# A change to a kernel

A Trainium2 kernel in raw Bass. Each change is traced through the code before it is run; then its result is given, and at the end why.

## The inputs

From the reference program:

~~~python
kernel_name = 'mk_flamingo_gated_d1_seqx_r8_a998d9'
~~~

The reference program's inputs, by name, type and shape:

~~~text
x: float32 [4, 256, 256]
ctx_1024: float32 [4, 256, 128]
g_xattn: float32 [1]
g_ffn: float32 [1]
L0_xattn_in_proj_w: float32 [256, 128]
L0_xattn_conv_w: float32 [256, 4]
L0_xattn_conv_b: float32 [256]
L0_xattn_x_proj_w: float32 [40, 256]
L0_xattn_dt_proj_w: float32 [256, 8]
L0_xattn_dt_proj_b: float32 [256]
L0_xattn_A_log: float32 [256, 16]
L0_xattn_D: float32 [256]
L0_ffn_gate_w: float32 [256, 8]
L0_ffn_w0: float32 [8, 256, 512]
L0_ffn_w1: float32 [8, 256, 512]
L0_ffn_wo: float32 [8, 512, 256]
L0_ffn_decoder_segment_ids: int32 [4, 256]
L0_ffn_decoder_positions: int32 [4, 256]
~~~

## The kernel

This version passes the check below. Parts that the changes do not touch are left out, as marked.

~~~python
from contextlib import ExitStack
import numpy as np
import concourse.bass as bass
from concourse import mybir
F32 = mybir.dt.float32
F32R = mybir.dt.float32r
I32 = mybir.dt.int32
U32 = mybir.dt.uint32
ALU = mybir.AluOpType
ACT = mybir.ActivationFunctionType
AX_X = mybir.AxisListType.X
P = 128
B, L, DX = 4, 256, 256
DM, DI, DS, DC, DR = 128, 256, 16, 4, 8
E, MH, TOPK = 8, 512, 2
TOK = B * L
NBLK = TOK // P
NQ = 2
QB = B // NQ
QT = QB * L
QBLK = QT // P
# ... lines 22 to 25 left out
TURN_X_AT, X_OUT_AT, BASE_AT, BASE_OUT_AT = (17, 29), (22, 34), (23, 35), (28, 40)
ADD_X_AT, ADD_GZ_AT, X2_OUT_AT = ((41, 42), (56, 57)), (43, 44), 49
ROUTER_AT, LOGITS_AT, STATS_AT, RSTD_AT, ROOT_AT = 50, 53, (50, 51, 52), 55, 54
# ... lines 29 to 35 left out
COLS = SLOTS + SLOTS % 2
BC_HI, BC_LO = 32, 64
RING = 4
C_RING = 4
def build(nc, x, ctx_1024, g_xattn, g_ffn, in_proj_w, conv_w, conv_b, x_proj_w, dt_proj_w, dt_proj_b,
          A_log, D, gate_w, w0, w1, wo, out):
    stack = ExitStack()
    with stack:
        def sb(name, shape, dt=F32):
            return stack.enter_context(nc.sbuf_tensor(name, shape, dt))
        def sem(name):
            return stack.enter_context(nc.semaphore(name))
# ... lines 48 to 57 left out
        ctx_sb = early_part(NBLK * DM).rearrange("p (t d) -> p t d", t=NBLK)
        ctxT = early_part(B * (L + DC - 1)).rearrange("p (b l) -> p b l", b=B)
        tapw = early_part(2 * DC * DM).rearrange("p (h k d) -> p h k d", h=2, k=DC)
        tapwT = early_part(2 * DC * P).rearrange("p (h k e) -> p h k e", h=2, k=DC)
        sp_relu, sp_ln, sp_rest = ([early_part(QT) for h in range(2)] for _ in range(3))
# ... lines 63 to 65 left out
        inw = early_part(2 * DM).rearrange("p (h d) -> p h d", h=2)
# ... lines 67 to 71 left out
        xT = sb("xT", [P, 2, QT])
# ... lines 73 to 75 left out
        zs = in_WO(2).rearrange("p e k n -> p (e k n)").rearrange("p (t d) -> p t d", t=NBLK)
        C_rep = in_WO(3).rearrange("p e k n -> p (e k n)").rearrange("p (r t) -> p r t", r=C_RING)
        sel = sb("sel", [P, 2 * DS], F32R)
        at_dA = nc.sbuf_base
        dA = sb("dA", [P, 2, QT])
        at_states = nc.sbuf_base
        states = sb("states", [P, RING, QT])
        at_hC = nc.sbuf_base
        hC = sb("hC", [P, 2, QT])
        at_u = nc.sbuf_base
# ... lines 86 to 91 stand in the diff
        before = sb("before", [P, P])
        Aneg = sb("Aneg", [P, 2, DS])
        xprojT = sb("xprojT", [P, 2, BC_LO + 2 * DS])
# ... lines 95 to 103 stand in the diff
        mv = sb("mv", [P, 2, NBLK, 2])
        vare = sb("vare", [P, 2, NBLK])
        std = sb("std", [P, 2, NBLK])
        rstd = sb("rstd", [P, 2, NBLK])
        nmr = sb("nmr", [P, NBLK])
        gate_sb = sb("gate_sb", [P, 2, E])
        lg = sb("lg", [P, QT])
        xproj_sb = lg[0:DR + 2 * DS, 0:DX]
        diag_D = lg[:, DX:2 * DX].rearrange("p (h e) -> p h e", h=2)
        ended = lg[:, 0:SLOTS * E].rearrange("p (s e) -> p s e", e=E)
        gc, gc_gz = sb("gc", [P, 2, E]), sb("gc_gz", [P, 2, E])
        base = sb("base", [P, NBLK, E])
# ... lines 116 to 120 left out
        result_id = sb("result_id", [P, NQ, TOPK, QBLK])
# ... lines 122 to 154 left out
        sp_exp = [dA[:, h, :] for h in range(2)] + [tapwT[:, h, :, :].rearrange("p k e -> p (k e)") for h in range(2)]
        delta, du = ([t[:, q, h, :] for q in range(NQ) for h in range(2)] for t in (delta_sb, du_sb))
# ... lines 157 to 162 left out
        w_hi, w_lo = (overlay(name, [P, NQ * TOPK * QBLK], at_dA + (6 + i) * 512) for i, name in enumerate(("w_hi", "w_lo")))
        slot_id = overlay("slot_id", [P, NQ * TOPK * QBLK, COLS], at_hC + 2 * DX * 4)
        xT_hi_t = overlay("xT_hi", [P, 2, 2, P], at_states + QT * 4)
        xT_lo_t = overlay("xT_lo", [P, 2, 2, P], at_states)
        hidT_hi, hidT_lo = (overlay(n, [P, 4, P], at_states + b * QT * 4) for n, b in (("hidT_hi", 2), ("hidT_lo", 3)))
        WO_hi, WO_lo = (overlay(n, [P, 4, DX], at_u + b * 4 * DX * 4) for n, b in (("WO_hi", 0), ("WO_lo", 1)))
        xT_hi, xT_lo = ([t[:, i, :, :] for i in range(2)] for t in (xT_hi_t, xT_lo_t))
# ... lines 170 to 176 stand in the diff
        PZ = [stack.enter_context(nc.psum_tensor(f"PZ{i}", [P, 512], F32)) for i in range(2)]
# ... lines 178 to 185 stand in the diff
        XD = [bank[i][0:BC_LO + 2 * DS, :] for i in (4, 5)]
        DRAW = [bank[i] for i in (6, 7, 6, 7)]
        DEC, BCR = bank[0:2], bank[2:4]
# ... lines 189 to 195 stand in the diff
        tanh_ok, stats_ok, std_ok, rstd_ok, zs_ok = map(sem, ("tanh_ok", "stats_ok", "std_ok", "rstd_ok", "zs_ok"))
        inwT_ps_ok, inwT_ok, xi_ps = map(sem, ("inwT_ps_ok", "inwT_ok", "xi_ps"))
        taps_ok = [sem("taps_ok0"), sem("taps_ok1")]
        conv_ps, u_ok, xd_ps, dt_ok, bc_hi, bc_lo, draw_ps, abs_ok, relu_ok, sp_exp_ok, sp_ln_ok, one_plus, rest_ok, base_ok = map(
            sem, ("conv_ps", "u_ok", "xd_ps", "dt_ok", "bc_hi", "bc_lo", "draw_ps", "abs_ok", "relu_ok", "sp_exp_ok", "sp_ln_ok",
                  "one_plus", "rest_ok", "base_ok"))
        delta_ok, du_ok = sem("delta_ok"), sem("du_ok")
        dec_clear, b_ps, c_ps, c_ok = sem("dec_clear"), sem("b_ps"), sem("c_ps"), sem("c_ok")
        diag_ok, gz_ok, x2_ps, logits_ok = sem("diag_ok"), sem("gz_ok"), sem("x2_ps"), sem("logits_ok")
        exp_done, dbu_done, scan_done, hc_done, y_done = map(sem, ("exp_done", "dbu_done", "scan_done", "hc_done", "y_done"))
        row_f_ok = sem("row_f_ok")
        x_stored, row_hot_ok, slot_id_ok, table_ps, y_at_ok, x_at_ok = map(
            sem, ("x_stored", "row_hot_ok", "slot_id_ok", "table_ps", "y_at_ok", "x_at_ok"))
        x2_ok, stats2_ok, std2_ok, rstd2_ok, xn_ok, logit_ps = map(
            sem, ("x2_ok", "stats2_ok", "std2_ok", "rstd2_ok", "xn_ok", "logit_ps"))
        gc_ok, xT_turned, xT_kept, base_ps, base_kept = map(
            sem, ("gc_ok", "xT_turned", "xT_kept", "base_ps", "base_kept"))
        route, mask_ok, rank_ps, egap_ok, slots_ok = map(
            sem, ("route", "mask_ok", "rank_ps", "egap_ok", "slots_ok"))
# ... lines 215 to 221 stand in the diff
                  "y_ps", "y_sb"))
        y_out = [sem("y_out0"), sem("y_out1")]
        slot_hot_ok, wts_ok, slot_w_ok, w_at_ps, w_at_ok = map(sem, ("slot_hot_ok", "wts_ok", "slot_w_ok", "w_at_ps", "w_at_ok"))
        stored = sem("stored")
# ... lines 226 to 235 left out
        def rows_hot(eng, q):
            n = TOPK * QBLK
            rf = row_f[:, q, :, :].rearrange("p k t -> p (k t)").rearrange("p (n o) -> p n o", o=1).to_broadcast((P, n, P))
            ri = iota_row[:, :].rearrange("p (o r) -> p o r", o=1).to_broadcast((P, n, P))
            eng.wait_ge(row_f_ok, 1)
# ... lines 241 to 268 stand in the diff
            store_rows(0)
            sp.wait_ge(exp_done, NT)
            sp.wait_ge(dbu_done, NT)
            load_WO(0)
            load_WO(1)
            sp.wait_ge(hc_done, NT)
            load_WO(3)
            sp.wait_ge(x2_ps, NQ * QB)
# ... lines 277 to 281 left out
        def _(pool):
            pool.memset(ident[:, :], 0.0).then_inc(consts, 1)
            pool.wait_ge(consts, 1)
            pool.affine_select(out=ident[:, :], in_=ident[:, :], compare_op=ALU.not_equal, fill=1.0, base=0,
                               pattern=[[-1, P]], channel_multiplier=1).then_inc(consts, 1)
# ... lines 287 to 290 left out
            pool.memset(before[:, :], 1.0).then_inc(consts, 1)
            pool.memset(carry[:, :, :], 1.0).then_inc(consts, 1)
            pool.wait_ge(consts, 6)
            pool.affine_select(out=before[:, :], in_=before[:, :], compare_op=ALU.is_gt, fill=0.0, base=0,
                               pattern=[[1, P]], channel_multiplier=-1).then_inc(consts, 1)
            pool.memset(carry[:, :, 0:1], 0.0).then_inc(consts, 1)
            for tab, pattern in ((iota_e, [[0, QBLK], [1, E]]), (iota_c, [[0, 1], [1, COLS]]), (iota_k, [[0, E], [P, NBLK]]),
                                 (iota_s, [[1, SLOTS], [0, E]])):
                pool.iota(tab[:, :, :], pattern=pattern, base=0, channel_multiplier=0,
# ... lines 300 to 309 stand in the diff
                pool.tensor_tensor(sp_rest[c], sp_relu[c], sp_rest[c], ALU.subtract).then_inc(base_ok, 1)
            def lower(i):
                pool.wait_ge(W_hi_ok, i + 1)
                pool.tensor_tensor(lo_part(i), whole_part(i), hi_part(i), ALU.subtract).then_inc(W_lo_pool, 1)
            def times_C(at, end):
                for n in range(at, end):
                    pair = n // 2
                    pool.wait_ge(c_ok, pair + 1)
                    pool.wait_ge(scan_done, n + 1)
                    if n >= 2:
                        pool.wait_ge(y_done, n - 1)
# ... lines 321 to 328 stand in the diff
            softplus_base(3)
            times_C(11, NT)
            for i in range(len(SPLIT_AT), POOL_SPLITS):
                lower(i)
            pool.wait_ge(x_stored, 16 * NQ)
# ... lines 334 to 341 left out
            pool.wait_ge(stored, 16 * NQ)
            for s in range(SLOTS):
# ... lines 344 to 347 left out
                pool.wait_ge(y_sb, s + 1)
                pool.indirect_dma_start(out=out, out_offset=bass.IndirectOffsetOnAxis(ap=y_at[:, s:s + 1], axis=0),
# ... lines 350 to 370 stand in the diff
                act.wait_ge(rstd2_ok, 2 * (blocks[-1] // QBLK + 1))
                for i in blocks:
                    act.activation(xn[:, i, :], xs[:, i, :], ACT.Identity, bias=nmr[:, i:i + 1],
                                   scale=rstd[:, 1, i:i + 1]).then_inc(xn_ok, 1)
            def x2_out(q):
                for r in range(QB):
                    b = q * QB + r
                    act.wait_ge(x2_ps, b + 1)
                    act.activation(xs[:, 2 * b:2 * b + 2, :].rearrange("p t d -> p (t d)"), PZ[r][:, :], ACT.Copy).then_inc(x2_ok, 1)
            def x_out(q):
                for k in range(2):
# ... lines 382 to 384 left out
                    act.activation(xT[:, k, :], PZ[k][:, :], ACT.Copy).then_inc(xT_kept, 1)
            def base_out(q):
                act.wait_ge(base_ps, q + 1)
                act.activation(base[:, q * QBLK:(q + 1) * QBLK, :].rearrange("p t e -> p (t e)"), PZ[0][:, 0:QBLK * E], ACT.Copy).then_inc(base_kept, 1)
            def upper(i):
# ... lines 390 to 401 stand in the diff
            act.wait_ge(std_ok, 1)
# ... lines 403 to 423 stand in the diff
                act.activation(DRAW[c], sp_exp[c], ACT.Identity, bias=1.0).then_inc(one_plus, 1)
            def exponent(c):
                act.wait_ge(abs_ok, c + 1)
                act.activation(sp_exp[c], sp_exp[c], ACT.Exp, scale=-1.0).then_inc(sp_exp_ok, 1)
            def logarithm(c):
                act.wait_ge(sp_exp_ok, c + 1)
                if c >= 2:
# ... lines 431 to 437 stand in the diff
                for n in range(at, end):
                    q, pair, h = n // (2 * DS), n // 2, n % 2
# ... lines 440 to 452 left out
                    if h == 0:
# ... lines 454 to 456 left out
                        act.activation(C_rep[:, pair % C_RING, :], BCR[(pair + 1) % 2], ACT.Copy).then_inc(c_ok, 1)
                    act.wait_ge(delta_ok, 2 * q + h + 1)
                    if n >= 2:
                        act.wait_ge(scan_done, n - 1)
                    act.activation(DEC[n % 2].rearrange("p (b l) -> p b l", b=QB)[:, :, 1:L],
                                   delta[2 * q + h].rearrange("p (b l) -> p b l", b=QB)[:, :, 1:L],
                                   ACT.Exp, scale=Aneg[:, h, pair % DS:pair % DS + 1]).then_inc(exp_done, 1)
# ... lines 464 to 475 stand in the diff
            act.wait_ge(dec_clear, 2)
            decay(0, 2)
# ... lines 478 to 481 left out
            magnitude(2)
# ... lines 483 to 493 left out
            logarithm(3)
            decay(13, ROOT_AT)
            root(0)
            act.preload_act_table_set("natural_log_exp_and_others")
            decay(ROOT_AT, NORM_AT[0])
            normed((0, 1))
            decay(NORM_AT[0], NORM_AT[1])
# ... lines 501 to 506 stand in the diff
            act.wait_ge(c_ps, NT // 2)
            for i in range(len(SPLIT_AT), DVE_SPLITS[1]):
# ... lines 509 to 511 left out
            normed(range(QBLK, NBLK))
            act.wait_ge(gap_ok, 1)
            act.activation(egap[:, :], gap[:, :], ACT.Exp).then_inc(egap_ok, 1)
# ... lines 515 to 543 left out
            def y_out_of_bank(s, i, reused):
# ... lines 545 to 547 left out
                act.activation(y_tile[i], bank[7][:, i * DX:(i + 1) * DX], ACT.Copy,
                               scale=w_at[:, bass.ds(s, 1)]).then_inc(y_sb, 1)
# ... lines 550 to 569 left out
            for s in range(SLOTS - 3, SLOTS):
                expert_tile(s, s % 2, 16 * ((s - 1) // 2))
# ... lines 572 to 578 stand in the diff
            pe.wait_ge(ld["inw"], 16)
            for h in range(2):
# ... lines 581 to 625 stand in the diff
                    pe.wait_ge(c_ok, pair)
                pe.matmul(BCR[pair % 2], sel[:, pair % DS:pair % DS + 1].to_broadcast((P, P)), BC[:, pair // DS, :], start=True, stop=True).then_inc(b_ps, 1)
            def spread_C(pair):
                pe.wait_ge(bc_lo, pair // DS + 1)
                if pair:
                    pe.wait_ge(dbu_done, 2 * pair)
                pe.matmul(BCR[(pair + 1) % 2], sel[:, DS + pair % DS:DS + pair % DS + 1].to_broadcast((P, P)), BC[:, pair // DS, :], start=True, stop=True).then_inc(c_ps, 1)
            def sum_states(n):
                q, m, h = n // (2 * DS), n // 2 % DS, n % 2
# ... lines 635 to 640 stand in the diff
                pe.matmul(PY[:, h, :], ident[:, :], hC[:, n % 2, :], start=False, stop=(m == DS - 1)).then_inc(y_done, 1)
            def through(at, end):
                for n in range(at, end):
# ... lines 644 to 649 left out
            def turn_x(q):
                if q:
                    pe.wait_ge(base_kept, q)
                else:
# ... lines 654 to 660 stand in the diff
                pe.wait_ge(gc_ok, 1)
                for r in range(QBLK):
                    for k in range(2):
                        mm = pe.matmul(PZ[0][:, r * E:(r + 1) * E], xT[:, k, r * P:(r + 1) * P], gc[:, k, :], start=(k == 0), stop=(k == 1))
                mm.then_inc(base_ps, 1)
            def add_x(q, r):
# ... lines 667 to 670 left out
                    pe.wait_ge(base_kept, NQ)
                for l in range(2):
# ... lines 673 to 682 stand in the diff
                for h in range(2):
                    pe.wait_ge(gz_ok, 2 * q + h + 1)
                    if not q:
# ... lines 686 to 692 stand in the diff
                pe.wait_ge(mask_ok, 1)
                m = mask[:, :, :, :].rearrange("p q t e -> p (q t e)")
                pe.matmul(RANKS[:, 0:NBLK * E], before[:, :], m, start=True, stop=True)
# ... lines 696 to 705 stand in the diff
            turn_x(0)
            through(TURN_X_AT[0] + 1, BASE_AT[0] + 1)
# ... lines 708 to 712 left out
            at = BASE_AT[1] + 1
            for r in range(QB):
                through(at, ADD_X_AT[0][r] + 1)
                add_x(0, r)
                at = ADD_X_AT[0][r] + 1
            for r in range(QB):
                through(at, ADD_GZ_AT[r] + 1)
                add_gz(0, r)
                at = ADD_GZ_AT[r] + 1
            through(at, ROUTER_AT + 1)
            router(0)
            at = ROUTER_AT + 1
            for r in range(QB):
                through(at, ADD_X_AT[1][r] + 1)
                add_x(1, r)
                at = ADD_X_AT[1][r] + 1
# ... lines 729 to 744 left out
            for j in range(n):
                if j % (n // NQ) == 0:
                    pe.wait_ge(row_hot_ok, j // (n // NQ) + 1)
                mm = pe.matmul(TABLE[:, 0:COLS], row_hot[:, j, :], slot_id[:, j, :], start=(j == 0), stop=(j == n - 1))
# ... lines 749 to 786 left out
            def down(s, i):
# ... lines 788 to 791 left out
                for n, (x, w) in enumerate(((hidT_hi, WO_hi), (hidT_hi, WO_lo), (hidT_lo, WO_hi))):
# ... lines 793 to 796 left out
                    for k in range(4):
                        mm = pe.matmul(bank[7][:, i * DX:(i + 1) * DX], x[:, k, :], w[:, k, :],
# ... lines 799 to 827 left out
        @block.vector
        def _(dve):
# ... lines 830 to 841 stand in the diff
            dve.wait_ge(stats_ok, NBLK)
            for i in range(NBLK):
                dve.bn_aggr(mv[:, 0, i, :], stats[:, 0, i, :]).then_inc(stats_ok, 1)
            dve.wait_ge(stats_ok, 2 * NBLK)
            dve.tensor_scalar(vare[:, 0, :], mv[:, 0, :, 1], EPS, None, ALU.add).then_inc(stats_ok, 1)
            def tap(h, back):
# ... lines 848 to 896 stand in the diff
                    dve.tensor_scalar(sp_rest[c], sp_exp[c], 1.0, None, ALU.add).then_inc(one_plus, 1)
# ... lines 898 to 914 stand in the diff
                dve.wait_ge(du_ok, 2 * q + h + 1)
                if n >= RING:
                    dve.wait_ge(hc_done, n - RING + 1)
                dve.tensor_tensor(states[:, n % RING, :], BCR[pair % 2], du[2 * q + h], ALU.mult).then_inc(dbu_done, 1)
            def scan(n):
                dve.wait_ge(exp_done, n + 1)
                dve.wait_ge(dbu_done, n + 1)
                dve.tensor_tensor_scan(states[:, n % RING, :], DEC[n % 2], states[:, n % RING, :], 0.0,
                                       ALU.mult, ALU.add).then_inc(scan_done, 1)
            def through(at, end):
                for n in range(at, end):
                    if n + 1 < NT:
                        drive(n + 1)
                    scan(n)
# ... lines 929 to 934 stand in the diff
                dve.tensor_tensor(zh, PY[:, h, :].rearrange("p (r l) -> p r l", r=QB), zh, ALU.mult).then_inc(gz_ok, 1)
            def row_stats(q, r):
                b = q * QB + r
                dve.wait_ge(x2_ok, b + 1)
                for i in range(2 * b, 2 * b + 2):
                    dve.bn_stats(stats[:, 1, i, :], xs[:, i, :]).then_inc(stats2_ok, 1)
            def variance(q):
                base = q * (2 * QBLK + 1)
# ... lines 943 to 1001 left out
                return steps[0]
            def need(step):
# ... lines 1004 to 1010 stand in the diff
                link(dve.tensor_copy(blocksum[:, :, :], RANKS[:, 64:64 + NBLK * E].rearrange("p (t e) -> p e t", e=E)))
                link(dve.tensor_tensor_scan(upto[:, :, :].rearrange("p e t -> p (e t)"), carry[:, :, :].rearrange("p e t -> p (e t)"),
                                            blocksum[:, :, :].rearrange("p e t -> p (e t)"), 0.0, ALU.mult, ALU.add))
                before_block = mark(dve.tensor_tensor(blocksum[:, :, :], upto[:, :, :], blocksum[:, :, :], ALU.subtract))
                cnt = upto[:, :, NBLK - 1:NBLK].to_broadcast((P, E, NBLK))
# ... lines 1016 to 1177 left out
~~~

## The check

Each version is built for the chip and then run in the instruction-level simulator with its race detector on. The run must end, and the outputs must be finite and agree with the reference within bounds. A version can fail by a data race, a semaphore race, a deadlock, NaN or inf, wrong values, a read of memory that it has not written, or a refusal by the build. The simulator fills memory that was never written with NaN and refuses most reads of bytes that still belong to an earlier tile.

## Change 1, to the kernel above

~~~diff
--- before.py
+++ after.py
@@ -86,6 +86,8 @@
         u = sb("u", [P, NQ, 2, QT])
         xn = u[:, :, :, :].rearrange("p q h t -> p (q h t)").rearrange("p (t d) -> p t d", t=NBLK)
         xs = sb("xs", [P, NBLK, DX])
+        x_cols = xs[:, :, :].rearrange("p t (d k) -> p t k d", k=2)
+        z_cols = zs.rearrange("p t (l r) -> p t r l", r=2)
         ident = sb("ident", [P, P])
         ones = sb("ones", [P, P])
         scaled_id = sb("scaled_id", [P, P])
@@ -95,9 +97,10 @@
         dtw_sb = sb("dtw_sb", [P, 2, DR])
         dtwT = sb("dtwT", [DR, 2, P])
         convw = sb("convw", [P, 2, DC])
-        cols = sb("cols", [P, 3, 2])
+        cols = sb("cols", [P, 2, 3])
         scratch = sb("scratch", [1, 1])
-        vec_rows = sb("vec_rows", [6, P])
+        vec_rows = sb("vec_rows", [3, DI])
+        neg_id = sb("neg_id", [P, P])
         gates = sb("gates", [P, 2])
         tg = sb("tg", [P, 2])
         stats = sb("stats", [P, 2, NBLK, 6])
@@ -170,7 +173,7 @@
         W0_hi, W1_hi = overlay("W0_hi", [P, E, 2, MH], at_W0_hi), overlay("W1_hi", [P, E, 2, MH], at_W1_hi)
         W0_lo, W1_lo = overlay("W0_lo", [P, E, 2, MH], at_W), overlay("W1_lo", [P, E, 2, MH], at_W + E * 2 * MH * 4)
         y_tile = [lg[:, i * DX:(i + 1) * DX] for i in range(2)]
-        dt_lo = xT[0:DR, :, :]
+        dt_w = xT[:, 0, :].rearrange("p (h e) -> p h e", h=2)
         PD = [stack.enter_context(nc.psum_tensor(f"PD{i}", [P, 512], F32)) for i in range(2)]
         PU = [stack.enter_context(nc.psum_tensor(f"PU{i}", [P, 512], F32)) for i in range(2)]
         PY = stack.enter_context(nc.psum_tensor("PY", [P, 2, QT], F32))
@@ -178,8 +181,9 @@
         bank = [PD[0][:, :], PD[1][:, :], PU[0][:, :], PU[1][:, :], PY[:, 0, :], PY[:, 1, :], PZ[0][:, :], PZ[1][:, :]]
         xprojT_ps = [bank[3][:, h * 64:h * 64 + DR + 2 * DS] for h in range(2)]
         dtwT_ps = [bank[3][0:DR, (h + 1) * P:(h + 2) * P] for h in range(2)]
-        cols_ps = bank[3][:, 3 * P:3 * P + 6]
+        cols_ps = [bank[3][:, 3 * P + 3 * h:3 * P + 3 * (h + 1)] for h in range(2)]
         gate_sum = bank[3][:, 3 * P + 8:3 * P + 8 + E]
+        dt_w_ps = bank[6]
         inwT_ps = bank[0][:, 0:2 * P]
         CONV = [bank[i] for i in (0, 1)]
         XI = [bank[i] for i in (2, 5)]
@@ -189,7 +193,7 @@
         LOGITS, RANKS = ((bank[7], bank[7]), (bank[0], bank[1])), bank[2]
         TABLE, WARMED = bank[3], bank[4]
         x_rows = nc.dram_tensor("x_rows", [TOK, DX], F32, kind="Internal").ap()
-        ld = {n: sem("ld_" + n) for n in ("ctx", "inw", "convw", "small", "x", "gates", "w", "wo")}
+        ld = {n: sem("ld_" + n) for n in ("ctx", "inw", "convw", "small", "rest", "x", "gates", "w", "wo")}
         consts = sem("consts")
         tapw_ok, ctxT_ps, ctxT_ok, tapT_ps, tapT_ok = map(sem, ("tapw_ok", "ctxT_ps", "ctxT_ok", "tapT_ps", "tapT_ok"))
         smallT_ps, small_ok, Aexp_ok, Aneg_ok, sel_ok = map(sem, ("smallT_ps", "small_ok", "Aexp_ok", "Aneg_ok", "sel_ok"))
@@ -215,7 +219,8 @@
         W_hi_ok, W_lo_pool, W_lo_dve, xT_split = map(sem, ("W_hi_ok", "W_lo_pool", "W_lo_dve", "xT_split"))
         w_hi_ok, w_lo_ok = sem("w_hi_ok"), sem("w_lo_ok")
         gap_ok, cols_ok, table_set = sem("gap_ok"), sem("cols_ok"), sem("table_set")
-        silu_table = sem("silu_table")
+        silu_table, neg_ok = sem("silu_table"), sem("neg_ok")
+        dt_w_made, dt_w_ok, tapw_act, first_tap, base_sum = map(sem, ("dt_w_made", "dt_w_ok", "tapw_act", "first_tap", "base_sum"))
         x_in = [sem("x_in0"), sem("x_in1")]
         xT_ps, xT_ok, g_ps, u_ps, silu_ok, hid_ok, hidT_ps, hidT_ok, hidT_split, WO_ok, WO_split, y_ps, y_sb = map(
             sem, ("xT_ps", "xT_ok", "g_ps", "u_ps", "silu_ok", "hid_ok", "hidT_ps", "hidT_ok", "hidT_split", "WO_ok", "WO_split",
@@ -241,28 +246,32 @@
             eng.tensor_tensor(row_hot[:, q * n:(q + 1) * n, :], ri, rf, ALU.is_equal).then_inc(row_hot_ok, 1)
         def delta_and_du(eng, c):
             eng.wait_ge(sp_ln_ok, c + 1)
-            eng.wait_ge(base_ok, c + 1)
-            eng.tensor_tensor(delta[c], sp_ln[c], sp_rest[c], ALU.add).then_inc(delta_ok, 1)
+            if c < 2:
+                eng.wait_ge(base_sum, c + 1)
+                eng.tensor_tensor(delta[c], DRAW[c], sp_ln[c], ALU.add).then_inc(delta_ok, 1)
+            else:
+                eng.wait_ge(base_ok, c - 1)
+                eng.tensor_tensor(delta[c], sp_ln[c], sp_rest[c], ALU.add).then_inc(delta_ok, 1)
             eng.wait_ge(delta_ok, c + 1)
             eng.tensor_tensor(du[c], delta[c], u[:, c // 2, c % 2, :], ALU.mult).then_inc(du_ok, 1)
         @block.sync
         def _(sp):
-            sp.dma_start(ctx_sb, ctx_1024.rearrange("b (r p) d -> p (b r) d", p=P)).then_inc(ld["ctx"], 16)
-            sp.dma_start(inw, in_proj_w.rearrange("(h p) d -> p h d", p=P)).then_inc(ld["inw"], 16)
-            sp.dma_start(convw[:, :, :], conv_w.rearrange("(h p) k -> p h k", p=P)).then_inc(ld["convw"], 16)
-            sp.dma_start(xs[:, :, :], x.rearrange("b (r p) d -> p (b r) d", p=P)).then_inc(ld["x"], 16)
-            sp.wait_ge(ld["small"], 16 * 7)
+            sp.dma_start(ctx_sb.rearrange("p (b r) d -> p b r d", r=2), ctx_1024.rearrange("b (p r) d -> p b r d", p=P)).then_inc(ld["ctx"], 16)
+            sp.dma_start(inw, in_proj_w.rearrange("(p h) d -> p h d", p=P)).then_inc(ld["inw"], 16)
+            sp.dma_start(xs[:, :, :].rearrange("p (b r) d -> p b r d", r=2), x.rearrange("b (p r) d -> p b r d", p=P)).then_inc(ld["x"], 16)
+            sp.wait_ge(ld["small"], 16 * 5)
+            sp.wait_ge(ld["rest"], 16 * 2)
             sp.wait_ge(ld["x"], 16)
             for e in range(E):
                 sp.dma_start(W0[:, e, :, :], w0[e].rearrange("(k p) m -> p k m", p=P)).then_inc(ld["w"], 16)
                 sp.dma_start(W1[:, e, :, :], w1[e].rearrange("(k p) m -> p k m", p=P)).then_inc(ld["w"], 16)
             def store_rows(q):
                 sp.wait_ge(xn_ok, QBLK * (q + 1))
-                sp.dma_start(x_rows[q * QT:(q + 1) * QT, :].rearrange("(t p) d -> p t d", p=P),
-                             xn[:, q * QBLK:(q + 1) * QBLK, :]).then_inc(x_stored, 16)
+                sp.dma_start(x_rows[q * QT:(q + 1) * QT, :].rearrange("(b p r) d -> p b r d", p=P, r=2),
+                             xn[:, q * QBLK:(q + 1) * QBLK, :].rearrange("p (b r) d -> p b r d", r=2)).then_inc(x_stored, 16)
                 sp.wait_ge(x2_ok, (q + 1) * QB)
-                sp.dma_start(out[q * QT:(q + 1) * QT, :].rearrange("(t p) d -> p t d", p=P),
-                             xs[:, q * QBLK:(q + 1) * QBLK, :]).then_inc(stored, 16)
+                sp.dma_start(out[q * QT:(q + 1) * QT, :].rearrange("(b p r) d -> p b r d", p=P, r=2),
+                             xs[:, q * QBLK:(q + 1) * QBLK, :].rearrange("p (b r) d -> p b r d", r=2)).then_inc(stored, 16)
             def load_WO(n):
                 for e in range(2 * n, 2 * n + 2):
                     sp.dma_start(WO[:, e, :, :], wo[e].rearrange("(k p) n -> p k n", p=P)).then_inc(ld["wo"], 16)
@@ -300,10 +309,15 @@
                           allow_small_or_imprecise_dtypes=True).then_inc(consts, 1)
             pool.iota(iota_row[:, :], pattern=[[1, P]], base=0, channel_multiplier=0,
                       allow_small_or_imprecise_dtypes=True).then_inc(consts, 1)
-            pool.iota(result_id[:, :, :, :], pattern=[[QT, NQ], [0, TOPK], [P, QBLK]], base=1, channel_multiplier=1,
-                      allow_small_or_imprecise_dtypes=True).then_inc(consts, 1)
+            for q in range(NQ):
+                pool.iota(result_id[:, q, :, :].rearrange("p k (b r) -> p k b r", r=2), pattern=[[0, TOPK], [L, QB], [1, 2]], base=q * QT + 1,
+                          channel_multiplier=2, allow_small_or_imprecise_dtypes=True).then_inc(consts, 1)
             pool.iota(spare_id[:, :], pattern=[[0, 1]], base=TOK + 1, channel_multiplier=1,
                       allow_small_or_imprecise_dtypes=True).then_inc(consts, 1)
+            pool.memset(neg_id[:, :], 0.0).then_inc(neg_ok, 1)
+            pool.wait_ge(neg_ok, 1)
+            pool.affine_select(out=neg_id[:, :], in_=neg_id[:, :], compare_op=ALU.not_equal, fill=-1.0, base=0,
+                               pattern=[[-1, P]], channel_multiplier=1).then_inc(neg_ok, 1)
             def softplus_base(c):
                 pool.wait_ge(relu_ok, c + 1)
                 pool.wait_ge(rest_ok, c + 1)
@@ -321,8 +335,6 @@
                     pool.tensor_tensor(hC[:, n % 2, :], states[:, n % RING, :], C_rep[:, pair % C_RING, :], ALU.mult).then_inc(hc_done, 1)
                     if n in SPLIT_AT:
                         lower(SPLIT_AT.index(n))
-            softplus_base(0)
-            softplus_base(1)
             times_C(0, 10)
             softplus_base(2)
             times_C(10, 11)
@@ -350,21 +362,35 @@
                                         in_=y_tile[s % 2], in_offset=None, compute_op=ALU.add).then_inc(y_out[s % 2], 16)
         @block.scalar
         def _(act):
+            act.dma_start(convw[:, :, :], conv_w.rearrange("(p h) k -> p h k", p=P)).then_inc(ld["convw"], 16)
+            act.dma_start(xproj_sb[:, :], x_proj_w).then_inc(ld["small"], 16)
+            act.dma_start(dtw_sb[:, :, :], dt_proj_w.rearrange("(p h) r -> p h r", p=P)).then_inc(ld["small"], 16)
             for v, vec in enumerate((conv_b, dt_proj_b, D)):
-                act.dma_start(vec_rows[2 * v:2 * v + 2, :], vec.rearrange("(h p) -> h p", p=P)).then_inc(ld["small"], 16)
-            act.dma_start(xproj_sb[:, :], x_proj_w).then_inc(ld["small"], 16)
-            act.dma_start(dtw_sb[:, :, :], dt_proj_w.rearrange("(h p) r -> p h r", p=P)).then_inc(ld["small"], 16)
-            act.dma_start(Aneg[:, :, :], A_log.rearrange("(h p) n -> p h n", p=P)).then_inc(ld["small"], 16)
-            act.dma_start(gate_sb[:, :, :], gate_w.rearrange("(k p) e -> p k e", p=P)).then_inc(ld["small"], 16)
+                act.dma_start(vec_rows[v:v + 1, :], vec.rearrange("(a n) -> a n", a=1)).then_inc(ld["small"], 16)
+            act.dma_start(gate_sb[:, :, :], gate_w.rearrange("(p k) e -> p k e", p=P)).then_inc(ld["rest"], 16)
+            act.dma_start(Aneg[:, :, :], A_log.rearrange("(p h) n -> p h n", p=P)).then_inc(ld["rest"], 16)
             for i, gv in enumerate((g_xattn, g_ffn)):
                 act.dma_start(gates[:, i:i + 1], gv.rearrange("(a n) -> a n", a=1).to_broadcast((P, 1))).then_inc(ld["gates"], 16)
+            act.wait_ge(ld["inw"], 16)
+            act.wait_ge(ld["convw"], 16)
+            for k in range(DC):
+                act.activation(tapw[:, 1, k, :], inw[:, 1, :], ACT.Copy, scale=convw[:, 1, k:k + 1]).then_inc(tapw_act, 1)
             act.wait_ge(inwT_ps_ok, 1)
             act.activation(inwT, inwT_ps, ACT.Copy).then_inc(inwT_ok, 1)
             for h in range(2):
                 act.wait_ge(tapT_ps, h + 1)
                 act.activation(tapwT[:, h, :, :].rearrange("p k e -> p (k e)"), bank[6 + h], ACT.Copy).then_inc(tapT_ok, 1)
-            act.wait_ge(ld["gates"], 32)
-            act.activation(tg[:, :], gates[:, :], ACT.Tanh).then_inc(tanh_ok, 1)
+            act.wait_ge(smallT_ps, 1)
+            act.activation(dtwT[:, :, :].rearrange("r h e -> r (h e)"), bank[3][0:DR, P:3 * P], ACT.Copy).then_inc(small_ok, 1)
+            for h in range(2):
+                act.activation(cols[:, h, :], cols_ps[h], ACT.Copy).then_inc(cols_ok, 1)
+                src = xprojT_ps[h][:, DR:DR + 2 * DS].rearrange("p (o n) -> p o n", o=1).to_broadcast((P, 2, 2 * DS))
+                act.activation(xprojT[:, h, BC_HI:].rearrange("p (r n) -> p r n", r=2), src, ACT.Copy).then_inc(small_ok, 1)
+            for h in range(2):
+                act.wait_ge(xi_ps, h + 1)
+                act.activation(u[:, 1, h, :], XI[h], ACT.Copy, scale=convw[:, h, DC - 1:DC]).then_inc(first_tap, 1)
+            act.wait_ge(dt_w_made, 1)
+            act.activation(dt_w.rearrange("p h e -> p (h e)"), dt_w_ps, ACT.Copy).then_inc(dt_w_ok, 1)
             act.wait_ge(stats_ok, NBLK * 2 + 1)
             act.activation(std[:, 0, :], vare[:, 0, :], ACT.Sqrt).then_inc(std_ok, 1)
             def normed(blocks):
@@ -390,12 +416,12 @@
                 act.activation(hi_part(i), whole_part(i), ACT.Copy).then_inc(W_hi_ok, 1)
             def silu_u(c):
                 q, h = divmod(c, 2)
-                act.wait_ge(cols_ok, 1)
+                act.wait_ge(cols_ok, 2)
                 if q:
-                    act.wait_ge(taps_ok[h], DC)
+                    act.wait_ge(taps_ok[h], DC - 1)
                 else:
                     act.wait_ge(conv_ps, c + 1)
-                act.activation(u[:, q, h, :], u[:, q, h, :] if q else CONV[c], ACT.Silu, bias=cols[:, 0, h:h + 1]).then_inc(u_ok, 1)
+                act.activation(u[:, q, h, :], u[:, q, h, :] if q else CONV[c], ACT.Silu, bias=cols[:, h, 0:1]).then_inc(u_ok, 1)
             def silu_z(i):
                 act.activation(zs[:, i, :], xs[:, i, :], ACT.Silu, bias=nmr[:, i:i + 1],
                                scale=rstd[:, 0, i:i + 1]).then_inc(zs_ok, 1)
@@ -403,21 +429,22 @@
             act.activation(scratch[:, :], std[0:1, 0, 0:1], ACT.Silu).then_inc(silu_table, 1)
             silu_u(0)
             act.wait_ge(rstd_ok, 2)
-            for i in range(3):
+            for i in range(4):
                 silu_z(i)
-            for c in range(1, 2 * NQ):
+            silu_u(1)
+            for c in range(2, 2 * NQ):
                 silu_u(c)
-            for i in range(3, NBLK):
-                silu_z(i)
-            act.preload_act_table_set("natural_log_exp_and_others")
-            act.wait_ge(ld["small"], 16 * 7)
-            act.activation(Aneg[:, :, :], Aneg[:, :, :], ACT.Exp).then_inc(Aexp_ok, 1)
+            act.wait_ge(ld["gates"], 32)
+            act.activation(tg[:, :], gates[:, :], ACT.Tanh).then_inc(tanh_ok, 1)
             def magnitude(c):
-                act.wait_ge(relu_ok, c + 1)
-                act.activation(sp_exp[c], DRAW[c], ACT.Abs, bias=cols[:, 1, c % 2:c % 2 + 1]).then_inc(abs_ok, 1)
+                if c < 2:
+                    act.wait_ge(draw_ps, c + 1)
+                else:
+                    act.wait_ge(relu_ok, c + 1)
+                act.activation(sp_exp[c], DRAW[c], ACT.Abs, bias=cols[:, c % 2, 1:2]).then_inc(abs_ok, 1)
             def positive(c):
                 act.wait_ge(draw_ps, c + 1)
-                act.activation(sp_relu[c], DRAW[c], ACT.Relu, bias=cols[:, 1, c % 2:c % 2 + 1]).then_inc(relu_ok, 1)
+                act.activation(sp_relu[c], DRAW[c], ACT.Relu, bias=cols[:, c % 2, 1:2]).then_inc(relu_ok, 1)
             def plus_one(c):
                 act.wait_ge(relu_ok, c + 1)
                 act.wait_ge(sp_exp_ok, c + 1)
@@ -431,7 +458,7 @@
                     act.wait_ge(rest_ok, c + 1)
                 act.activation(sp_ln[c], sp_exp[c], ACT.Ln, bias=1.0).then_inc(sp_ln_ok, 1)
             def rows_hi(q):
-                act.wait_ge(dt_ok, q + 1)
+                act.wait_ge(xd_ps, q + 1)
                 act.wait_ge(consts, 3)
                 act.activation(BC[0:BC_LO + 2 * DS, q, :], XD[q], ACT.Copy).then_inc(bc_hi, 1)
             def decay(at, end):
@@ -464,12 +491,15 @@
             def root(q):
                 act.wait_ge(stats2_ok, (q + 1) * (2 * QBLK + 1))
                 act.activation(std[:, 1, q * QBLK:(q + 1) * QBLK], vare[:, 1, q * QBLK:(q + 1) * QBLK], ACT.Sqrt).then_inc(std2_ok, 1)
+            magnitude(0)
+            act.preload_act_table_set("natural_log_exp_and_others")
+            act.wait_ge(ld["rest"], 16 * 2)
+            act.activation(Aneg[:, :, :], Aneg[:, :, :], ACT.Exp).then_inc(Aexp_ok, 1)
+            exponent(0)
             rows_hi(0)
-            magnitude(0)
+            logarithm(0)
             magnitude(1)
-            exponent(0)
             exponent(1)
-            logarithm(0)
             logarithm(1)
             rows_hi(1)
             act.wait_ge(Aneg_ok, 1)
@@ -501,6 +531,9 @@
             normed((2, 3))
             decay(NORM_AT[1], NT)
             act.wait_ge(exp_done, NT)
+            act.preload_act_table_set("silu_and_others")
+            for i in (QBLK, QBLK + 2, QBLK + 1, QBLK + 3):
+                silu_z(i)
             act.wait_ge(silu_table, 1)
             act.activation(scratch[:, :], std[0:1, 0, 0:1], ACT.Sqrt).then_inc(table_set, 1)
             act.wait_ge(b_ps, NT // 2)
@@ -572,7 +605,9 @@
             y_out_of_bank(SLOTS - 1, (SLOTS - 1) % 2, 16 * ((SLOTS - 1) // 2))
         @block.tensor
         def _(pe):
-            pe.wait_ge(consts, 3)
+            pe.wait_ge(consts, 2)
+            for _ in range(8):
+                pe.matmul(bank[3][:, 0:P], ident[:, :], ident[:, :], start=True, stop=True)
             pe.wait_ge(ld["ctx"], 16)
             for t in range(NBLK):
                 pe.transpose(bank[4 + t // 4][:, (t % 4) * P:(t % 4 + 1) * P], ctx_sb[:, t, :], ident[:, :]).then_inc(ctxT_ps, 1)
@@ -581,45 +616,63 @@
                 mm = pe.transpose(inwT_ps[:, h * P:(h + 1) * P], inw[:, h, :], ident[:, :])
             mm.then_inc(inwT_ps_ok, 1)
             for h in range(2):
-                pe.wait_ge(tapw_ok, DC * (h + 1))
+                pe.wait_ge(tapw_act if h else tapw_ok, DC)
                 for k in range(DC):
                     mm = pe.transpose(bank[6 + h][:, k * P:(k + 1) * P], tapw[:, h, k, :], ident[:, :])
                 mm.then_inc(tapT_ps, 1)
+            pe.wait_ge(ld["small"], 16 * 5)
+            for h in range(2):
+                pe.transpose(dtwT_ps[h], dtw_sb[:, h, :], ident[:, :])
+            for h in range(2):
+                pe.transpose(cols_ps[h], vec_rows[:, :].rearrange("v (e h) -> v h e", h=2)[:, h, :], ident[0:3, 0:3])
+                mm = pe.transpose(xprojT_ps[h], xproj_sb[:, :].rearrange("k (e h) -> k h e", h=2)[:, h, :], ident[0:DR + 2 * DS, 0:DR + 2 * DS])
+            mm.then_inc(smallT_ps, 1)
             pe.wait_ge(ctxT_ok, 3)
             pe.wait_ge(inwT_ok, 1)
             for h in range(2):
                 pe.matmul(XI[h].rearrange("p (b l) -> p b l", b=QB), inwT[:, h * P:(h + 1) * P], ctxT[:, QB:, DC - 1:],
                           start=True, stop=True).then_inc(xi_ps, 1)
-            pe.wait_ge(ld["small"], 16 * 7)
-            for h in range(2):
-                pe.transpose(xprojT_ps[h], xproj_sb[:, h * P:(h + 1) * P], ident[0:DR + 2 * DS, 0:DR + 2 * DS])
-                pe.transpose(dtwT_ps[h], dtw_sb[:, h, :], ident[:, :])
-            pe.wait_ge(consts, 4)
-            for k in range(2):
-                pe.matmul(gate_sum, ones[:, :], gate_sb[:, k, :], start=(k == 0), stop=(k == 1))
-            pe.transpose(cols_ps, vec_rows[:, :], ident[0:6, 0:6]).then_inc(smallT_ps, 1)
-            for h in range(2):
+            def conv(h):
                 pe.wait_ge(tapT_ok, h + 1)
                 for k in range(DC):
                     mm = pe.matmul(CONV[h].rearrange("p (b l) -> p b l", b=QB), tapwT[:, h, k, :],
                                    ctxT[:, 0:QB, k:k + L], start=(k == 0), stop=(k == DC - 1))
                 mm.then_inc(conv_ps, 1)
+            conv(0)
+            pe.wait_ge(tapT_ok, 2)
+            pe.wait_ge(small_ok, 1)
+            for h in range(2):
+                mm = pe.matmul(dt_w_ps[:, h * DI:(h + 1) * DI], xproj_sb[0:DR, :].rearrange("k (e h) -> k h e", h=2)[:, h, :],
+                               dtwT[:, :, :].rearrange("r h e -> r (h e)"), start=(h == 0), stop=(h == 1))
+            mm.then_inc(dt_w_made, 1)
+            conv(1)
             def x_dbl(q):
                 for h in range(2):
                     mm = pe.matmul(XD[q], xprojT[:, h, :], u[:, q, h, :], start=(h == 0), stop=(h == 1))
                 mm.then_inc(xd_ps, 1)
-            def delta_raw(q):
-                pe.wait_ge(dt_ok, q + 1)
+            def delta_raw(c):
+                q, to = divmod(c, 2)
                 for h in range(2):
-                    if q:
-                        pe.wait_ge(abs_ok, h + 1)
-                    pe.matmul(DRAW[2 * q + h], dtwT[:, h, :], dt_lo[:, q, :], start=True, stop=True).then_inc(draw_ps, 1)
+                    pe.wait_ge(u_ok, 2 * q + h + 1)
+                    mm = pe.matmul(DRAW[c], dt_w[:, h, to * P:(to + 1) * P], u[:, q, h, :], start=(h == 0), stop=(h == 1))
+                mm.then_inc(draw_ps, 1)
+            pe.wait_ge(dt_w_ok, 1)
+            delta_raw(0)
             pe.wait_ge(small_ok, 4)
-            pe.wait_ge(u_ok, 2)
             x_dbl(0)
-            delta_raw(0)
-            pe.wait_ge(u_ok, 4)
-            x_dbl(1)
+            delta_raw(1)
+            pe.wait_ge(ld["rest"], 16 * 2)
+            pe.wait_ge(consts, 4)
+            for k in range(2):
+                mm = pe.matmul(gate_sum, ones[:, :], gate_sb[:, k, :], start=(k == 0), stop=(k == 1))
+            mm.then_inc(smallT_ps, 1)
+            def softplus_sum(c):
+                pe.wait_ge(relu_ok, c + 1)
+                pe.wait_ge(abs_ok, c + 1)
+                pe.matmul(DRAW[c], ident[:, :], sp_relu[c], start=True, stop=False)
+                pe.wait_ge(neg_ok, 2)
+                pe.wait_ge(rest_ok, c + 1)
+                pe.matmul(DRAW[c], neg_id[:, :], sp_rest[c], start=False, stop=True).then_inc(base_sum, 1)
             def spread_B(pair):
                 pe.wait_ge(bc_lo, pair // DS + 1)
                 if pair:
@@ -635,6 +688,7 @@
                 if m == 0:
                     if q:
                         pe.wait_ge(gz_ok, h + 1)
+                    pe.wait_ge(bc_lo, 2)
                     pe.wait_ge(diag_ok, 2)
                     pe.matmul(PY[:, h, :], diag_D[:, h, :], u[:, q, h, :], start=True, stop=False)
                 pe.wait_ge(hc_done, n + 1)
@@ -654,7 +708,7 @@
                     pe.wait_ge(delta_ok, 2 * NQ)
                 for k in range(2):
                     for r in range(QBLK):
-                        mm = pe.transpose(PZ[k][:, r * P:(r + 1) * P], xs[:, q * QBLK + r, k * P:(k + 1) * P], ident[:, :])
+                        mm = pe.transpose(PZ[k][:, r * P:(r + 1) * P], x_cols[:, q * QBLK + r, k, :], ident[:, :])
                     mm.then_inc(xT_turned, 1)
             def base_logits(q):
                 pe.wait_ge(xT_kept, 2 * q + 2)
@@ -673,10 +727,10 @@
                     pe.matmul(PZ[r][:, l * DX:(l + 1) * DX], ident[:, :], xs[:, q * QBLK + 2 * r + l, :], start=(l == 0), stop=False)
             def add_gz(q, r):
                 pe.wait_ge(gz_ok, 2 * q + 2)
+                x2 = PZ[r][:, :].rearrange("p (l e h) -> p l h e", l=2, h=2)
                 for l in range(2):
                     for h in range(2):
-                        at = l * DX + h * P
-                        mm = pe.matmul(PZ[r][:, at:at + P], zs[:, q * QBLK + 2 * r + h, l * P:(l + 1) * P], scaled_id[:, :], start=False, stop=(l == 1 and h == 1))
+                        mm = pe.matmul(x2[:, l, h, :], z_cols[:, q * QBLK + 2 * r + h, l, :], scaled_id[:, :], start=False, stop=(l == 1 and h == 1))
                 mm.then_inc(x2_ps, 1)
             def router(q):
                 pe.wait_ge(gc_ok, 3)
@@ -686,7 +740,7 @@
                         pe.wait_ge(x2_ok, QB)
                     for r in range(QBLK):
                         at = h * 64 + r * E
-                        mm = pe.matmul(LOGITS[q][h][:, at:at + E], zs[:, q * QBLK + 2 * (r // 2) + h, r % 2 * P:(r % 2 + 1) * P],
+                        mm = pe.matmul(LOGITS[q][h][:, at:at + E], z_cols[:, q * QBLK + 2 * (r // 2) + h, r % 2, :],
                                        gc_gz[:, h, :], start=True, stop=True)
                     mm.then_inc(logit_ps, 1)
             def ranks():
@@ -696,10 +750,18 @@
                 pe.matmul(RANKS[:, 64:64 + NBLK * E], ones[:, :], m, start=True, stop=True).then_inc(rank_ps, 1)
             pe.wait_ge(sel_ok, 1)
             pe.wait_ge(consts, 7)
+            pe.wait_ge(gc_ok, 1)
             spread_B(0)
             spread_C(0)
+            softplus_sum(0)
+            pe.wait_ge(u_ok, 4)
+            pe.wait_ge(taps_ok[1], DC - 1)
+            x_dbl(1)
+            softplus_sum(1)
             spread_B(1)
-            delta_raw(1)
+            for c in range(2, 2 * NQ):
+                pe.wait_ge(delta_ok, c - 1)
+                delta_raw(c)
             spread_C(1)
             spread_B(2)
             through(0, TURN_X_AT[0] + 1)
@@ -830,12 +892,13 @@
             dve.memset(ctxT[:, :, 0:DC - 1], 0.0).then_inc(ctxT_ok, 1)
             dve.wait_ge(ld["inw"], 16)
             dve.wait_ge(ld["convw"], 16)
-            for h in range(2):
-                for k in range(DC):
-                    dve.tensor_scalar(tapw[:, h, k, :], inw[:, h, :], convw[:, h, k:k + 1], None, ALU.mult).then_inc(tapw_ok, 1)
+            for k in range(DC):
+                dve.tensor_scalar(tapw[:, 0, k, :], inw[:, 0, :], convw[:, 0, k:k + 1], None, ALU.mult).then_inc(tapw_ok, 1)
             for q in range(NQ):
                 dve.wait_ge(ctxT_ps, 4 * (q + 1))
-                dve.tensor_copy(ctxT[:, q * QB:(q + 1) * QB, DC - 1:], bank[4 + q].rearrange("p (b l) -> p b l", b=QB)).then_inc(ctxT_ok, 1)
+                dve.tensor_copy(ctxT[:, q * QB:(q + 1) * QB, DC - 1:].rearrange("p b (l r) -> p b r l", r=2),
+                                bank[4 + q].rearrange("p (b r l) -> p b r l", b=QB, r=2)).then_inc(ctxT_ok, 1)
+            dve.memset(xprojT[:, :, 0:BC_HI], 0.0).then_inc(small_ok, 1)
             dve.wait_ge(ld["x"], 16)
             for i in range(NBLK):
                 dve.bn_stats(stats[:, 0, i, :], xs[:, i, :]).then_inc(stats_ok, 1)
@@ -848,49 +911,42 @@
                 q_u = u[:, 1, h, :].rearrange("p (b l) -> p b l", b=QB)
                 xi = XI[h].rearrange("p (b l) -> p b l", b=QB)
                 w = convw[:, h, DC - 1 - back:DC - back]
-                if back == 0:
-                    dve.wait_ge(xi_ps, h + 1)
-                    dve.tensor_scalar(q_u, xi, w, None, ALU.mult).then_inc(taps_ok[h], 1)
+                if back == 1:
+                    dve.wait_ge(first_tap, h + 1)
                 else:
-                    dve.wait_ge(taps_ok[h], back)
-                    dve.scalar_tensor_tensor(out=q_u[:, :, back:], in0=xi[:, :, 0:L - back], scalar=w, in1=q_u[:, :, back:],
-                                             op0=ALU.mult, op1=ALU.add).then_inc(taps_ok[h], 1)
-            tap(0, 0)
-            tap(1, 0)
+                    dve.wait_ge(taps_ok[h], back - 1)
+                dve.scalar_tensor_tensor(out=q_u[:, :, back:], in0=xi[:, :, 0:L - back], scalar=w, in1=q_u[:, :, back:],
+                                         op0=ALU.mult, op1=ALU.add).then_inc(taps_ok[h], 1)
+            tap(0, 1)
+            tap(1, 1)
             dve.wait_ge(std_ok, 1)
             dve.reciprocal(rstd[:, 0, :], std[:, 0, :]).then_inc(rstd_ok, 1)
             dve.wait_ge(rstd_ok, 1)
             dve.scalar_tensor_tensor(out=nmr[:, :], in0=mv[:, 0, :, 0], scalar=-1.0, in1=rstd[:, 0, :],
                                      op0=ALU.mult, op1=ALU.mult).then_inc(rstd_ok, 1)
-            dve.wait_ge(smallT_ps, 1)
-            dve.tensor_copy(cols[:, :, :].rearrange("p v h -> p (v h)"), cols_ps).then_inc(cols_ok, 1)
-            dve.memset(xprojT[:, :, DR:BC_HI], 0.0).then_inc(small_ok, 1)
-            for h in range(2):
-                dve.tensor_copy(xprojT[:, h, 0:DR], xprojT_ps[h][:, 0:DR])
-                src = xprojT_ps[h][:, DR:DR + 2 * DS].rearrange("p (o n) -> p o n", o=1).to_broadcast((P, 2, 2 * DS))
-                dve.tensor_copy(xprojT[:, h, BC_HI:].rearrange("p (r n) -> p r n", r=2), src).then_inc(small_ok, 1)
-            dve.tensor_copy(dtwT[:, :, :].rearrange("r h e -> r (h e)"), bank[3][0:DR, P:3 * P]).then_inc(small_ok, 1)
-            for back in range(1, DC):
+            for back in range(2, DC):
                 for h in range(2):
                     tap(h, back)
-            dve.scalar_tensor_tensor(out=gc[:, :, :], in0=gate_sum.rearrange("p (o e) -> p o e", o=1).to_broadcast((P, 2, E)), scalar=-1.0 / DX,
-                                     in1=gate_sb[:, :, :], op0=ALU.mult, op1=ALU.add).then_inc(gc_ok, 1)
-            dve.wait_ge(gc_ok, 1)
-            dve.tensor_scalar(gc_gz[:, :, :], gc[:, :, :], tg[:, 0:1], None, ALU.mult).then_inc(gc_ok, 1)
+            def centred_gate():
+                dve.wait_ge(smallT_ps, 2)
+                dve.wait_ge(small_ok, 4)
+                dve.scalar_tensor_tensor(out=gc[:, :, :], in0=gate_sum.rearrange("p (o e) -> p o e", o=1).to_broadcast((P, 2, E)), scalar=-1.0 / DX,
+                                         in1=gate_sb[:, :, :], op0=ALU.mult, op1=ALU.add).then_inc(gc_ok, 1)
+                dve.wait_ge(gc_ok, 1)
+                dve.wait_ge(tanh_ok, 1)
+                dve.tensor_scalar(gc_gz[:, :, :], gc[:, :, :], tg[:, 0:1], None, ALU.mult).then_inc(gc_ok, 1)
+                dve.tensor_scalar(scaled_id[:, :], ident[:, :], tg[:, 0:1], None, ALU.mult).then_inc(gc_ok, 1)
+            dve.wait_ge(cols_ok, 2)
             dve.wait_ge(small_ok, 4)
             for h in range(2):
-                dve.tensor_scalar(diag_D[:, h, :], ident[:, :], cols[:, 2, h:h + 1], None, ALU.mult).then_inc(diag_ok, 1)
-            dve.tensor_scalar(scaled_id[:, :], ident[:, :], tg[:, 0:1], None, ALU.mult).then_inc(gc_ok, 1)
-            def dt_out(q):
-                dve.wait_ge(xd_ps, q + 1)
-                dve.tensor_copy(dt_lo[:, q, :], XD[q][0:DR, :]).then_inc(dt_ok, 1)
+                dve.tensor_scalar(diag_D[:, h, :], ident[:, :], cols[:, h, 2:3], None, ALU.mult).then_inc(diag_ok, 1)
             def rows_lo(q):
                 dve.wait_ge(bc_hi, q + 1)
                 rows = slice(BC_LO, BC_LO + 2 * DS)
                 dve.tensor_tensor(BC[rows, q, :], XD[q][rows, :], BC[rows, q, :], ALU.subtract).then_inc(bc_lo, 1)
             def relu(c):
-                dve.wait_ge(draw_ps, c + 1)
-                dve.tensor_scalar(sp_relu[c], DRAW[c], cols[:, 1, c % 2:c % 2 + 1], 0.0, ALU.add, ALU.max).then_inc(relu_ok, 1)
+                dve.wait_ge(abs_ok, c + 1)
+                dve.tensor_scalar(sp_relu[c], DRAW[c], cols[:, c % 2, 1:2], 0.0, ALU.add, ALU.max).then_inc(relu_ok, 1)
             def rounding(c):
                 if c < 2:
                     dve.wait_ge(sp_exp_ok, c + 1)
@@ -898,17 +954,16 @@
                 dve.wait_ge(one_plus, c + 1)
                 dve.scalar_tensor_tensor(out=sp_rest[c], in0=sp_rest[c] if c < 2 else DRAW[c], scalar=1.0, in1=sp_exp[c],
                                          op0=ALU.subtract, op1=ALU.subtract).then_inc(rest_ok, 1)
-            dt_out(0)
             relu(0)
+            rows_lo(0)
+            rounding(0)
             relu(1)
-            rows_lo(0)
+            centred_gate()
             dve.wait_ge(Aexp_ok, 1)
             dve.tensor_scalar(Aneg[:, :, :], Aneg[:, :, :], -1.0, None, ALU.mult).then_inc(Aneg_ok, 1)
             for i in range(2):
                 dve.memset(DEC[i].rearrange("p (b l) -> p b l", b=QB)[:, :, 0:1], 0.0).then_inc(dec_clear, 1)
-            rounding(0)
             rounding(1)
-            dt_out(1)
             def drive(n):
                 q, pair, h = n // (2 * DS), n // 2, n % 2
                 dve.wait_ge(b_ps, pair + 1)
@@ -929,6 +984,7 @@
             def gated(q, h):
                 it = 2 * q + h
                 dve.wait_ge(y_done, NT // NQ * q + 2 * DS - 1 + h)
+                dve.wait_ge(zs_ok, QBLK * q + QB * (h + 1) if q else QBLK)
                 if it:
                     dve.wait_ge(gz_ok, it)
                 zh = zs[:, :, :].rearrange("p (r h) l -> p h r l", h=2)[:, h, 2 * q:2 * q + 2, :]
@@ -1004,7 +1060,7 @@
                 dve.wait_ge(route, step)
             def places():
                 dve.wait_ge(rank_ps, 1)
-                dve.wait_ge(consts, 15)
+                dve.wait_ge(consts, 16)
                 n = NQ * TOPK * QBLK
                 of_n = lambda t: t[:, :, :, :].rearrange("p q k t -> p (q k t)")
                 rk = rank[:, :, :, :].rearrange("p q t e -> p (q t) e")
~~~

### Trace

1. Hunks in order.
   - Views `x_cols` and `z_cols` are added. `cols` becomes [P,2,3], `vec_rows` becomes [3,256], `neg_id` is new. `dt_lo` gives way to `dt_w` in `xT[:,0,:]`.
   - `cols_ps` is split by h in bank 3, and `dt_w_ps` is bank 6. New semaphores are `rest`, `neg_ok`, `dt_w_made`, `dt_w_ok`, `tapw_act`, `first_tap`, `base_sum`.
   - `delta_and_du` reads `DRAW[c]` for c<2. Loads and stores use interleaved rows. `result_id` is made by two iotas, so the `consts` wait goes from 15 to 16.
   - Pool drops `softplus_base(0)` and `(1)`.
   - ACT gains the `convw` DMA, taps for h=1, copies of dtwT, cols, xprojT and dt_w, the first tap, and later `silu_z` calls.
   - PE gains warm-up matmuls, early small transposes, the `dt_w` product, `softplus_sum`, and a changed `delta_raw`.
   - DVE loses the small copies, keeps the `xprojT` memset, and gets `centred_gate` and a `zs_ok` wait in `gated`.

2. Loads. `small` now has xproj, dtw and three vector rows: 5 × 16 = 80, matching `16 * 5`. `rest` has gate and A_log: 32, matching `16 * 2`. Both waits are for the full total, so order among those DMAs does not matter.

3. Warm-up. PE waits `consts, 2`, the second increment being the `affine_select` on `ident`. Eight matmuls write bank 3 columns 0:128, and the later transposes there are on the same engine. No other engine reads bank 3 before `smallT_ps`.

4. Taps for the weights. DVE makes h=0 (`tapw_ok` to 4) and ACT makes h=1 (`tapw_act` to 4). PE waits `tapw_act if h else tapw_ok` for DC=4. Each semaphore has one incrementing engine, so these are unambiguous.

5. Small transposes in bank 3. dtwT takes columns 128:384, cols takes 384:387 and 387:390, xprojT takes 0:40 and 64:104. There is no overlap. The last transpose gives `smallT_ps`=1, and ACT waits for 1 before it reads. PE's next write to bank 3 is `gate_sum`, after `small_ok, 4`, which needs both ACT xprojT copies.

6. Who increments `small_ok` now?
   - DVE: `dve.memset(xprojT[:, :, 0:BC_HI], 0.0).then_inc(small_ok, 1)`, one.
   - ACT: the `dtwT` copy, one, then the two xprojT copies.
   - Total 4. Waits for 4 (PE before `x_dbl(0)`, DVE in `centred_gate` and before `diag_D`) need every increment and are sound.
   - The new wait is different: `pe.wait_ge(small_ok, 1)` stands before the `dt_w_ps` matmul, whose moving operand is `dtwT`. Its intent is the ACT copy.

7. Can the DVE memset alone meet that wait? The memset follows the two DVE copies into `ctxT`, which need `ctxT_ps` 8. It needs nothing from `smallT_ps` or from ACT's copies. The value goes 0 to 1 at the memset while ACT may still be ahead of the `dtwT` copy. Conversely, ACT's copy waits on `smallT_ps`, and PE's transposes before it wait on `tapw_ok`, `tapw_act`, `inw` and `small`; none waits on the `ctxT` copies. So the copy may also be the first increment. The two increments are unordered, and either can satisfy the wait.

8. Does another PE wait close it? Before the product PE waits `ctxT_ok` 3, `inwT_ok` 1, `tapT_ok` 1 in `conv(0)` and then `tapT_ok` 2. On ACT the order is inwT copy, two tapwT copies (`tapT_ok` 1, 2), wait `smallT_ps`, then dtwT copy. `tapT_ok` 2 is before the dtwT copy, so it says nothing of it. `ctxT_ok` 3 is the DVE copy just before the memset. `conv(0)` spends time but orders nothing. The Trainium skill's overview page says engines run in parallel and synchronise only through semaphores. Nothing else orders ACT's write of `dtwT` before PE's read.

9. Consequence of step 8. If the memset is first, PE may read `dtwT` unwritten or in flight. With likely timings, four 512-column matmuls in `conv(0)` cover a 256-column ACT copy, so values would probably be right in one simulated run, while the ordering defect stays visible to the detector.

10. Bank 6. `tapT_ok, 2` precedes the `dt_w_ps` write. Its first matmul has start and the second has not; the halves are disjoint, and cleared bits make the second overwrite, as the skill's PSUM page gives. ACT copies after `dt_w_made`, and `delta_raw(0)` reuses bank 6 after `dt_w_ok`. Closed.

11. `XI[0]` is bank 2 and `XI[1]` bank 5. ACT's first tap precedes DVE taps by `first_tap`. `x_dbl(1)` into bank 5 waits `taps_ok[1]` 3. `spread_B(0)` into bank 2 waits `gc_ok` 1, issued behind all taps in DVE's strict FIFO. `spread_C(0)` into bank 3 follows the gate_sum read by the same increment.

12. Softplus. c=0: abs (ACT), relu (DVE waits `abs_ok` 1), then rounding, then `softplus_sum(0)` waits relu, abs and rest. `delta_raw(2)` into bank 6 waits `delta_ok` 1. For c=2, `base_ok` c-1 = 1 is right with two pool increments. Which engine calls `delta_and_du` for c<2 is left out.

13. Progress. `centred_gate` waits `smallT_ps` 2 (after `u_ok` 2 and `delta_raw(1)`) and `tanh_ok` (after the `silu_u` calls); neither needs DVE beyond completed taps. No cycle shows. `gated(1,0)` waits `zs_ok` 6: four early blocks plus blocks 4 and 6, the h=0 ones. `gated(1,1)` waits 8. Sound.

14. Interleaving. Local row 2p+r is used for loads, stores and `result_id` (channel multiplier 2, inner [1,2], base q·512+1). `x_cols`, `cols_ps` and `x2` use the same feature split d = 2p+k. Consistent.

15. Ranking. The forecast is a fault at `pe.wait_ge(small_ok, 1)`: two unordered increments from DVE and ACT can meet it, in every schedule a detector would consider. The same hole could be named a data race on `dtwT`, but the ambiguous wait is met first. Everything else traced closes.

Verdict before the run: it fails with a semaphore race (chance of passing: 8 in 100).

### Result

The version failed with a data race.

~~~text
RaceCondition: Single-core race (core 0)
WRITE(dtwT) without proper synchronization with prior op READ(dtwT) which is PE instruction #40, but this WRITE is only synchronized with PE instructions through #32.
Prior Instruction I-1539 :  PE Matmult out=[dt.float32@PZ0_set+256:[[512, 128], [1, 256]]] in=[dt.float32@dtwT_set:[[256, 8], [1, 256]], dt.float32@lg_set+1:[[512, 8], [2, 128]]] start_tensor_calc=False stop_tensor_calc=True tile_size=(32, 128) tile_position=(0, 0)  update:S[dt_w_made]++1
Current Instruction I-678 : ACT Activation wait:S[smallT_ps]>=1 out=[dt.float32@dtwT_set:[[256, 8], [1, 256]]] in=[dt.float32@PU1_set+128:[[512, 8], [1, 256]], 0, 1, 0] func=ActivationFunctionType.Copy  update:S[small_ok]++1
~~~

## Trying a fix

Step 8 found it: PE read #40, the second `dt_w_ps` matmul, passed `small_ok` 1 before ACT's write I-678 of `dtwT`, which is synchronised only through PE #32. The wait must cover that copy; 4, all increments, also leaves none uncounted.

~~~diff
--- before.py
+++ after.py
@@ -641,5 +641,5 @@
             conv(0)
             pe.wait_ge(tapT_ok, 2)
-            pe.wait_ge(small_ok, 1)
+            pe.wait_ge(small_ok, 4)
             for h in range(2):
                 mm = pe.matmul(dt_w_ps[:, h * DI:(h + 1) * DI], xproj_sb[0:DR, :].rearrange("k (e h) -> k h e", h=2)[:, h, :],
~~~

`small_ok` receives one DVE and three ACT increments, so 4 includes the `dtwT` copy whatever their order. None of those four needs `dt_w_made` or `conv(1)`, so the longer wait closes no cycle. The banks, taps and softplus counts also recount cleanly. The remaining risk is a fault first reached after this early stop, likely in left-out lines or in the interleaved rows, hence a moderate allowance for failure. Chance of passing: 77 in 100.

The patched version passed the check.

The run confirms that waiting for 4 orders PE's read behind ACT's `dtwT` copy; the patched version was not run on a chip. It cures the fault but adds more order than needed. The product now also waits for DVE's memset and both `xprojT` copies, so it gives up any overlap with them. PE's later `small_ok` 4 wait before `x_dbl(0)` is now redundant and could be dropped.

## Why change 1 failed

The deciding rule comes from the code and the message: a count below the total names no producer when another engine's increment can supply it. In the earlier passing kernel DVE made every `small_ok` increment, and PE waited for all 4. A chip would be exposed too (not run): the Trainium skill's "The Big Picture" page says engines synchronise only through semaphores, so PE could multiply stale `dtwT`.

The trace in hindsight. Steps 6 to 8 reached the cause. Step 15 chose the wrong class: "the ambiguous wait is met first" had no support. Steps 7 and 8 had already shown that a stale read was possible, which makes `dtwT` a data race.

Step 9 led there with "four 512-column matmuls in `conv(0)` cover a 256-column ACT copy". It assumed that `conv(0)` overlaps the `dtwT` copy. From ACT, `conv(0)` needs nothing later than `tapT_ok` 1, so it can run while ACT makes the second `tapwT` copy. The product then waits `tapT_ok, 2`, after which ACT has yet to do the `dtwT` copy. Lining up those two queues would have shown PE's read likely to come first. The message reports that order: PE's read is the prior operation and ACT's write the current one.

Step 11 rests on "strict FIFO". A second chain is printed: `relu(0)` waits `abs_ok`, and `magnitude(0)` follows `silu_u(2)` and `silu_u(3)`, which wait on the taps.

To carry over. When a change moves one of a shared semaphore's increments to another engine and adds a wait below the full total, list which increments can meet it. Then line up both queues from their last common wait to see whether the guarded read can precede the write.
